# A change to a kernel

A Trainium2 kernel in raw Bass. Each change is traced through the code before it is run; then its result is given, and at the end why.

## The inputs

From the reference program:

~~~python
kernel_name = 'mk_decoder_postln_d1_seqx_r4_9ef18f'
~~~

The reference program's inputs, by name, type and shape:

~~~text
x: float32 [16, 128, 256]
ctx_1024: float32 [16, 128, 256]
L0_attn_wq_lin: float32 [256, 256]
L0_attn_bq_lin: float32 [256]
L0_attn_wk_lin: float32 [256, 256]
L0_attn_bk_lin: float32 [256]
L0_attn_wv_lin: float32 [256, 256]
L0_attn_bv_lin: float32 [256]
L0_attn_wq_loc: float32 [256, 256]
L0_attn_bq_loc: float32 [256]
L0_attn_wk_loc: float32 [256, 256]
L0_attn_bk_loc: float32 [256]
L0_attn_wv_loc: float32 [256, 256]
L0_attn_bv_loc: float32 [256]
L0_attn_wo: float32 [256, 256]
L0_attn_bo: float32 [256]
L0_attn_wg1: float32 [768, 256]
L0_attn_bg1: float32 [256]
L0_attn_wg2: float32 [256, 256]
L0_attn_bg2: float32 [256]
L0_attn_rel_bias: float32 [129, 16]
L0_attn_ln_g: float32 [256]
L0_attn_ln_b: float32 [256]
L0_xattn_Wq: float32 [256, 256]
L0_xattn_Wk: float32 [256, 256]
L0_xattn_Wv: float32 [256, 256]
L0_xattn_Wo: float32 [256, 256]
L0_ffn_router_weight: float32 [32, 256]
L0_ffn_router_bias: float32 [32]
L0_ffn_gate_w: float32 [32, 128, 256]
L0_ffn_up_w: float32 [32, 128, 256]
L0_ffn_down_w: float32 [32, 256, 128]
L0_ffn_shared_gate_w: float32 [256, 256]
L0_ffn_shared_up_w: float32 [256, 256]
L0_ffn_shared_down_w: float32 [256, 256]
~~~

## The kernel

This version passes the check below. Parts that the changes do not touch are left out, as marked.

~~~python
from contextlib import ExitStack
import concourse.bass as bass
import numpy as np
from concourse import mybir
F32 = mybir.dt.float32
F16 = mybir.dt.float16
ALU = mybir.AluOpType
ACT = mybir.ActivationFunctionType
AX_X = mybir.AxisListType.X
U32 = mybir.dt.uint32
P = 128
D = 256
KT = D // P
NB = 16
NH = 16
HD = D // NH
HALF = 32
NG = 4
GH = NH // NG
LN_EPS = 1e-5
NE = 32
NGRP = 4
EG = NE // NGRP
TOPK = 4
EI = 128
EW = 6 * EI
# ... lines 27 to 32 stand in the diff
BLOCKS = CAP // P
NDEST = NB * P * TOPK
RW = D + 2
PAD_DEST = 1 << 20
PAD = -3e38
# ... lines 38 to 44 stand in the diff
W1COLS = 2816
# ... lines 46 to 55 left out
W_PIECES = [(0, c * WCHUNK, WCHUNK) for c in (*FIRST_PIECES, *range(NPROJ, W1COLS // WCHUNK))] + [(1, c, 228) for c in range(0, W2COLS, 228)]
# ... lines 57 to 60 left out
def wait(eng, sem, value):
    if not isinstance(value, int) or value > 0:
        eng.wait_ge(sem, value)
def live(n, count=NB):
    return 0 <= n < count
def pair_done(n):
    return live(n) and n % 2 == 1
def unrolled(lag, step, count=NB):
    for i in range(count + lag):
        step(i, i % 2, i // 2)
class Turns:
    def __init__(self, orders, lags, reads, emptied, counts={}, every={}):
        self.orders, self.lags, self.reads, self.emptied, self.counts, self.every = orders, lags, reads, emptied, counts, every
    def wait(self, pe, use, n):
        i = n + self.lags[use]
        for order in self.orders:
            k = order.index(use) if use in order else 0
            while use in order and i + k // len(order) >= 0:
                k -= 1
                prev = order[k % len(order)]
                tile = i + k // len(order) - self.lags[prev]
                each = self.every.get(prev, 1)
                if 0 <= tile < self.counts.get(prev, NB) and (tile + 1) % each == 0:
                    pe.wait_ge(self.emptied[prev], self.reads.get(prev, 1) * (tile + 1) // each)
                    break
def decoder_kernel(nc, x, ctx_t, wcat, vecs, rowvecs, rel_bias, consts, masks, experts, rbias_d, out):
    es = ExitStack()
    with es:
        def sb(name, shape, dt=F32, st=es):
            return st.enter_context(nc.sbuf_tensor(name, shape, dt))
        stage_sems = []
        def sem(name):
            stage_sems.append(nc.alloc_semaphore(name=name))
            return stage_sems[-1]
        banks = [es.enter_context(nc.psum_tensor(f"bank{i}", [P, 512], F32)) for i in range(8)]
        xs = sb("xs", [P, NB, D])
        hT = sb("hT", [P, NB, 2, KT, P], F16)
        w2_hi = sb("w2_hi", [P, KT, W2COLS], F16)
        w2_lo = sb("w2_lo", [P, KT, W2COLS], F16)
        ident = sb("ident", [P, P])
        par = sb("par", [P, 2])
# ... lines 102 to 107 stand in the diff
        rel_in = sem("rel_in")
        w_in = [sem(f"w_in{c}") for c in range(WB)]
        w_hi_done = sem("w_hi_done")
        w_lo_done, w_lo_late = sem("w_lo_done"), sem("w_lo_late")
# ... lines 112 to 123 stand in the diff
            w_hi = s1("w_hi", [P, KT, W1COLS], F16)
# ... lines 125 to 128 left out
            rows = s1("rows", [P, 4 * D])
# ... lines 130 to 219 left out
                def _(sp):
                    def piece(c):
                        t, col, width = W_PIECES[c]
                        wait_split(sp, c - WB)
                        sp.dma_start(wst[:, c % WB, :, 0:width], w_tiles[:, :, t * W1COLS + col:t * W1COLS + col + width]).then_inc(w_in[c % WB], 16)
                    sp.dma_start(xs[:, 0], x_tiles[:, 0]).then_inc(x_first, 16)
                    sp.dma_start(ident[:], consts[:, 0:P]).then_inc(const_in, 16)
                    sp.dma_start(vec[:], vecs).then_inc(const_in, 16)
                    sp.dma_start(par[:], masks).then_inc(const_in, 16)
                    sp.dma_start(xs[:, 1:4, :], x_tiles[:, 1:4, :]).then_inc(x_in[0], 16)
                    for c in range(3, NPROJ):
                        piece(c)
                    sp.dma_start(xs[:, 4:8, :], x_tiles[:, 4:8, :]).then_inc(x_in[1], 16)
                    sp.dma_start(rows[:], rowvecs.rearrange("(a n) -> a n", a=1).broadcast_to([P, 4 * D])
                                 ).then_inc(rows_in, 16)
                    sp.dma_start(rel[:].rearrange("p g h k -> p (g h k)"), rel_bias).then_inc(rel_in, 16)
                    for c in range(NPROJ, len(W_PIECES)):
                        piece(c)
                        if c in (8, 10):
                            k = {8: 2, 10: 3}[c]
                            sp.dma_start(xs[:, 4 * k:4 * k + 4, :], x_tiles[:, 4 * k:4 * k + 4, :]).then_inc(x_in[k], 16)
                    sp.wait_ge(pad_set, 3)
                    sp.dma_start(x_rows[NE * CAP:NE * CAP + P, :], padrow[:]).then_inc(padded, 16)
# ... lines 243 to 831 left out
        nc.clear_and_free_semaphores(stage_sems[lasting:])
        nc.all_engine_barrier()
        c = Shared()
        c.sem, c.banks, c.x_rows, c.y_rows = sem, banks, x_rows, y_rows
        c.xs, c.xT, c.w_hi, c.w_lo = xs, hT, w2_hi, w2_lo
        c.ident, c.par, c.neghalf = ident, par, neghalf
        c.tri, c.rbias = sb("tri", [P, P]), sb("rbias", [P, NE])
        c.ones = sb("ones", [P, P])
        c.we_hi, c.we_lo = ([sb(f"{name}{j}", [P, 1 + j // 4, NE * EI], F16) for j in range(5)] for name in ("we_hi", "we_lo"))
        c.first, c.count = sb("first", [P, NE]), sb("count", [P, NE])
# ... lines 842 to 854 stand in the diff
    done = [0]
    def link(instruction):
        done[0] += 1
        instruction.then_inc(sem, 1)
        eng.wait_ge(sem, per * n + done[0])
        assert done[0] <= per
    return link
def half(h, p, lag):
    return h + (p - lag) // 2
def cross_attention(nc, c, ctx_t, experts, consts, rbias_d, out):
    sem, banks, xs, w_hi, w_lo, ident, par, neghalf = c.sem, c.banks, c.xs, c.w_hi, c.w_lo, c.ident, c.par, c.neghalf
    ctx_tiles = ctx_t.rearrange("(k p) (b t) -> p k b t", p=P, t=P)
    shared = c
# ... lines 868 to 896 stand in the diff
        xrstd = s2("xrstd", [P, 2, 1])
        o_bank, shared_banks = banks[4], banks[0:4] + banks[5:8]
        o_heads = o_bank[:, 0:NH * (HD + 1)].rearrange("p (h d) -> p h d", h=NH)
        LAGS = {"TX": 6, "XPV": 3, "S0": 3, "S1": 3, "XT2": 5, "P3": 4, "CN": 7, "LG": 6, "XWO": 5, "S2": 3, "S3": 3, "P1": 3,
# ... lines 901 to 911 left out
        filled = {u: sem(f"xps_{u}") for u in LAGS}
        emptied = {u: x2_ready if u == "XWO" else sem(f"xrd_{u}") for u in LAGS}
# ... lines 914 to 962 left out
        xpv_ps, xpv_rec, xpv_rd = sem("xpv_ps"), sem("xpv_rec"), sem("xpv_rd")
# ... lines 964 to 966 left out
        spread = [sem(f"spread{k}") for k in range(RR)]
        score_step, group_step, pick_step, mask_step, weight_step = (sem(f"{name}_step") for name in ("score", "group", "pick", "mask", "weight"))
        place_step, slot_step, pay_step = sem("place_step"), sem("slot_step"), sem("pay_step")
        SCORE_STEPS, GROUP_STEPS, PICK_STEPS, MASK_STEPS, WEIGHT_STEPS = 3, 11, 5, 6, 5
        PLACE_STEPS, SLOT_STEPS, PAY_STEPS = 2, 5, 4
        def pair(parts, piece, n):
            return parts[piece][:, :, 2 * n * EI:(2 * n + 2) * EI]
        def arrived(piece):
# ... lines 975 to 991 stand in the diff
                def context(n):
                    if live(n):
                        wait(sp, clo_r, n - 1)
                        sp.dma_start(cst[:, n % 2], ctx_tiles[:, :, n]).then_inc(ctx_in[n % 2], 16)
                def expert(n, k):
                    if live(n):
                        wait(sp, we_lo_done[k], len(PIECES[k]) * n)
                        sp.dma_start(east[:, k], experts[:, n, k]).then_inc(we_in[k], 16)
                def spread_rows(n):
                    if live(n):
                        q = n % RR
                        sp.wait_ge(xhl_lo, n + 1)
                        wait(sp, shared.scattered[q], 16 * TOPK * (n // RR))
                        sp.dma_start(rows4[:, q, :, 0:D], xhl[:, n % 4].bitcast(U32).rearrange("p s d -> p (s d)").unsqueeze(1).to_broadcast([P, TOPK, D])
                                     ).then_inc(spread[q], 16)
                for i in range(NB + 7):
                    expert(i - 2, 0)
# ... lines 1009 to 1015 stand in the diff
                             (grep[:], PAD), (cand[:, :, NE:], PAD), (crep[:], PAD)):
                    pool.memset(t, v).then_inc(ones_set, 1)
                def c_low(n):
                    if live(n):
# ... lines 1020 to 1022 left out
                        pool.tensor_tensor(c_lo[:, n % 2], cst[:, n % 2], c_hi[:, n % 2], ALU.subtract).then_inc(clo_r, 1)
# ... lines 1024 to 1049 left out
                def scatter(n, k):
                    if live(n):
# ... lines 1052 to 1056 left out
                        pool.indirect_dma_start(shared.x_rows, bass.IndirectOffsetOnAxis(ap=slot_ix[:, n, k:k + 1], axis=0),
                                                rows4[:, q, k], None).then_inc(shared.scattered[q], 16)
                for i in range(NB + 10):
# ... lines 1060 to 1066 left out
                    xhl_low(i - 6)
# ... lines 1068 to 1073 stand in the diff
                def c_high(n):
                    if live(n):
# ... lines 1076 to 1078 left out
                        act.activation(c_hi[:, n % 2], cst[:, n % 2], ACT.Copy).then_inc(chi_r, 1)
# ... lines 1080 to 1158 left out
                for i in range(NB + 11):
# ... lines 1160 to 1179 left out
                    x1T_(i - 1)
# ... lines 1181 to 1187 stand in the diff
                dve.wait_ge(ones_set, 7)
                dve.tensor_copy(shared.count[:], shared.first[:]).then_inc(count_set, 1)
                dve.wait_ge(count_set, 1)
                def mins(n, g):
                    if live(n):
                        dve.wait_ge(xsc_ps[g], n + 1)
                        wait(dve, xsc_exp[g], n - 1)
                        dve.tensor_reduce(mnx[:, n % 2, g], sc_bank[g][:].rearrange("p (h k) -> p h k", h=GH), AX_X, ALU.min).then_inc(xmn_r[g], 1)
# ... lines 1196 to 1300 left out
                        link(dve.tensor_tensor(slots[:], room["CN"][:, 0:2 * NE].rearrange("p (s e) -> p s e", s=2),
                                               shared.count[:].unsqueeze(1).to_broadcast([P, 2, NE]), ALU.add))
                        dve.tensor_tensor(shared.count[:], room["CN"][:, 2 * NE:3 * NE], shared.count[:], ALU.add).then_inc(emptied["CN"], 1)
# ... lines 1304 to 1337 left out
                        dve.tensor_tensor(xs[:, 2 * n:2 * n + 2], room["SD"][:].rearrange("p (b d) -> p b d", b=2), xs[:, 2 * n:2 * n + 2], ALU.add
                                          ).then_inc(emptied["SD"], 1)
                for i in range(NB + 9):
# ... lines 1341 to 1365 left out
                    picks(i - 4)
# ... lines 1367 to 1372 stand in the diff
                pe.wait_ge(rc_in, 64)
                pe.wait_ge(id16_r, 1)
                W = (w_hi, w_lo)
                C = (c_hi, c_lo)
                def products(u, lhs, rhs, tiles, width, first=True):
                    for m in range(tiles):
                        t = 0
                        for x_, y_ in ((0, 0), (0, 1), (1, 0)):
                            for k in range(KT):
                                last = pe.matmul(room[u][:, m * width:(m + 1) * width], lhs(x_, k, m), rhs(y_, k, m),
                                                 start=first and t == 0, stop=t == 5)
                                t += 1
                    last.then_inc(filled[u], 1)
# ... lines 1386 to 1470 left out
                def counts(n):
                    if pair_done(n):
# ... lines 1473 to 1475 left out
                        for at, parts in ((0, ((shared.tri, 0),)), (NE, ((shared.tri, 1), (shared.ones, 0))), (2 * NE, ((shared.ones, 0), (shared.ones, 1)))):
                            for t, (sums, b) in enumerate(parts):
                                done = pe.matmul(CN[:, at:at + NE], sums[:], selc[:, b], start=t == 0, stop=t == len(parts) - 1)
                        done.then_inc(filled["CN"], 1)
                def sh_in(n, b):
                    if live(n, NCH):
                        wait_turn(pe, f"GU{b}", n)
                        for j, col in enumerate((C_SG, C_SU)):
                            for m in range(KT):
                                t = 0
                                for x_, y_ in ((0, 0), (1, 0), (0, 1)):
                                    for k in range(KT):
                                        done = pe.matmul(gate_up(b, j)[:, m], W[x_][:, k, col + m * P:col + (m + 1) * P], shared.xT[:, 2 * n + b, y_, k],
# ... lines 1489 to 1491 left out
                def sh_out(n):
                    if live(n, NCH):
                        H = (sh_hi, sh_lo)
# ... lines 1495 to 1497 left out
                for i in range(NB + 10):
# ... lines 1499 to 1517 left out
# ... lines 1518 to 1778 stand in the diff
# ... lines 1779 to 1781 left out
    aps = {n: nc.dram_tensor(f"in_{n}", v.shape, mybir.dt.from_np(v.dtype), kind="ExternalInput").ap() for n, v in arrays.items()}
# ... lines 1783 to 1786 left out
def host_arrays(a):
    L, X, F = "L0_attn_", "L0_xattn_", "L0_ffn_"
    wg1 = a[L + "wg1"]
    wcat = np.concatenate(
# ... lines 1791 to 1801 left out
    place = np.arange(P, dtype=np.float32)
# ... lines 1803 to 1805 left out
    consts = np.concatenate([eye, earlier, np.tile(first_row + 1, (P, 1)), place[:, None],
# ... lines 1807 to 1814 left out
~~~

## The check

Each version is built for the chip and then run in the instruction-level simulator with its race detector on. The run must end, and the outputs must be finite and agree with the reference within bounds. A version can fail by a data race, a semaphore race, a deadlock, NaN or inf, wrong values, a read of memory that it has not written, or a refusal by the build. The simulator fills memory that was never written with NaN and refuses most reads of bytes that still belong to an earlier tile. The race detector takes semaphore waits and drains, with what follows from them, as order. Queue order serves between TensorE's matmuls and transposes, except in the row-tile case below; on another engine it does not order a compute instruction's write after an earlier compute instruction's read, whatever the distance. It also counts as data races, when nothing orders them, two engines on one PSUM bank and 32-partition quadrant, reads included; two matmuls from different row tiles of one tiling mode into one bank and quadrant; and two Pool instructions in which different Q7 cores both read or both write the same 16 partitions, the cores being counted from each operand's start partition. A wait on an engine's compute instruction covers its earlier compute instructions. Most reads of SBUF or PSUM bytes last written under another tensor's name are refused, padding included.

## Change 1, to the kernel above

~~~diff
--- before.py
+++ after.py
@@ -27,6 +27,8 @@
 PIECES = ((0, 1, 2), (3, 4))
 NCH = NB // 2
 FIRST_SH = 17
+PAD_GROUPS = 4
+PADS_SP = 20
 ROUTE_SCALE = 2.5
 NT = NB * TOPK + NE
 CAP = NB * P + P
@@ -38,7 +40,7 @@
 TAKEN = 3e38
 QK_SCALE = float(HD) ** -0.5
 NEG = -1e30
-TAB_STEPS = 19
+TAB_STEPS = 20
 RR = 3
 C_KVLIN, C_VLOC, C_QLIN, C_QLOC, C_KLOC = 0, 512, 768, 1024, 1280
 C_WG1, C_WG2, C_WO = 1536, 2304, 2560
@@ -102,6 +104,12 @@
         vec = sb("vec", [P, NVEC])
         neghalf = sb("neghalf", [P, 1])
         padrow = sb("padrow", [P, RW], U32)
+        x_rows = nc.dram_tensor("x_rows", ((NE * BLOCKS + 1) * P, RW), U32, kind="Internal").ap()
+        y_rows = nc.dram_tensor("y_rows", (NDEST, D), F32, kind="Internal").ap()
+        x_tiles = x.rearrange("b p d -> p b d")
+        w_tiles = wcat.rearrange("(k p) c -> p k c", p=P)
+        padded = sem("padded")
+        lasting = len(stage_sems)
         x_in = [sem(f"x_in{c}") for c in range(4)]
         x_first = sem("x_first")
         const_in, rows_in = sem("const_in"), sem("rows_in")
@@ -112,12 +120,7 @@
         parq_ready, bo_ready = sem("parq_ready"), sem("bo_ready")
         setup = sem("setup")
         halfbg_ready = sem("halfbg_ready")
-        pad_set, padded = sem("pad_set"), sem("padded")
-        x_rows = nc.dram_tensor("x_rows", ((NE * BLOCKS + 1) * P, RW), U32, kind="Internal").ap()
-        y_rows = nc.dram_tensor("y_rows", (NDEST, D), F32, kind="Internal").ap()
-        x_tiles = x.rearrange("b p d -> p b d")
-        w_tiles = wcat.rearrange("(k p) c -> p k c", p=P)
-        lasting = len(stage_sems)
+        pad_set = sem("pad_set")
         with ExitStack() as st:
             def s1(name, shape, dt=F32):
                 return sb(name, shape, dt, st)
@@ -842,13 +845,9 @@
         c.ident16 = sb("ident16", [P, P], F16)
         c.padrow, c.padded = padrow, padded
         c.scattered = [sem(f"scattered{k}") for k in range(RR)]
-        c.fill_row, c.fill_r, c.filled = sb("fill_row", [P, NE], U32), sem("fill_r"), sem("filled")
-        kept = len(stage_sems)
+        c.fill_row, c.fill_r, c.filled = sb("fill_row", [P, NE], U32), sem("fill_r"), [sem(f"filled{k}") for k in range(PAD_GROUPS)]
+        c.known, c.k_in = sb("known", [P, 1 + NE]), sem("k_in")
         cross_attention(nc, c, ctx_t, experts, consts, rbias_d, out)
-        nc.all_engine_barrier()
-        nc.clear_and_free_semaphores(stage_sems[kept:])
-        nc.all_engine_barrier()
-        expert_layer(nc, c, consts, out)
 class Shared:
     pass
 def chain(eng, sem, per, n):
@@ -868,29 +867,33 @@
     with ExitStack() as st:
         def s2(name, shape, dt=F32):
             return st.enter_context(nc.sbuf_tensor(name, shape, dt))
-        cst = s2("cst", [P, 2, KT, P])
-        c_hi = s2("c_hi", [P, 2, KT, P], F16)
-        c_lo = s2("c_lo", [P, 2, KT, P], F16)
+        with ExitStack() as until_tiles:
+            def s2u(name, shape, dt=F32):
+                return until_tiles.enter_context(nc.sbuf_tensor(name, shape, dt))
+            cst = s2u("cst", [P, 2, KT, P])
+            c_hi = s2u("c_hi", [P, 2, KT, P], F16)
+            c_lo = s2u("c_lo", [P, 2, KT, P], F16)
+            xq_hi = s2u("xq_hi", [P, 2, KT, P], F16)
+            xq_lo = s2u("xq_lo", [P, 2, KT, P], F16)
+            xk_hi = s2u("xk_hi", [P, 2, KT, 2, P], F16)
+            xk_lo = s2u("xk_lo", [P, 2, KT, 2, P], F16)
+            xv_hi = s2u("xv_hi", [P, 2, NH, HD + 1], F16)
+            xv_lo = s2u("xv_lo", [P, 2, NH, HD + 1], F16)
+            scx = s2u("scx", [P, NG, GH, P])
+            pTx_hi = s2u("pTx_hi", [P, 2, GH, P], F16)
+            pTx_lo = s2u("pTx_lo", [P, 2, GH, P], F16)
+            ao = s2u("ao", [P, 2, D])
+            aox = s2u("aox", [P, 2, 2, D], F16)
+            aT = s2u("aT", [P, 2, 2, KT, P], F16)
+        layer = expert_layer(nc, c, st, consts, out)
         with ExitStack() as to_queries:
             x1 = to_queries.enter_context(nc.sbuf_tensor("x1", [P, 2, 2, D], F16))
             x1T = to_queries.enter_context(nc.sbuf_tensor("x1T", [P, 2, 2, KT, P], F16))
         shid = s2("shid", [P, 2, KT, P])
         sh_hi = s2("sh_hi", [P, 2, KT, P], F16)
         sh_lo = s2("sh_lo", [P, 2, KT, P], F16)
-        xq_hi = s2("xq_hi", [P, 2, KT, P], F16)
-        xq_lo = s2("xq_lo", [P, 2, KT, P], F16)
-        xk_hi = s2("xk_hi", [P, 2, KT, 2, P], F16)
-        xk_lo = s2("xk_lo", [P, 2, KT, 2, P], F16)
-        xv_hi = s2("xv_hi", [P, 2, NH, HD + 1], F16)
-        xv_lo = s2("xv_lo", [P, 2, NH, HD + 1], F16)
-        scx = s2("scx", [P, NG, GH, P])
         mnx = s2("mnx", [P, 2, NG, GH])
-        pTx_hi = s2("pTx_hi", [P, 2, GH, P], F16)
-        pTx_lo = s2("pTx_lo", [P, 2, GH, P], F16)
         rsx = s2("rsx", [P, 2, NH])
-        ao = s2("ao", [P, 2, D])
-        aox = s2("aox", [P, 2, 2, D], F16)
-        aT = s2("aT", [P, 2, 2, KT, P], F16)
         xstats = s2("xstats", [P, 2, 6])
         xmv = s2("xmv", [P, 2, 2])
         xvar = s2("xvar", [P, 2, 1])
@@ -975,17 +978,18 @@
             k = int(piece >= len(PIECES[0]))
             at = 2 * EI * (piece - k * len(PIECES[0]))
             return east[:, k, at:at + 2 * EI * (1 + piece // 4)].rearrange("p (h w) -> p h w", w=2 * EI)
-        def pad_rows(eng, kind, part):
+        def pad_rows(eng, kind, first, end):
             eng.wait_ge(shared.fill_r, 1)
             _, rows = nc.values_load_multi_w_load_instructions(
-                shared.fill_row[0:1, part * NE // 2:(part + 1) * NE // 2], engines=[kind], min_val=0, max_val=NE * CAP - P,
+                shared.fill_row[0:1, first:end], engines=[kind], min_val=0, max_val=NE * CAP - P,
                 skip_runtime_bounds_check_because="an expert's rows start at a multiple of CAP and are at most CAP - P")
-            for v in rows:
-                eng.dma_start(shared.x_rows[bass.ds(v, P), :], shared.padrow[:]).then_inc(shared.filled, 16)
+            for e, v in enumerate(rows, first):
+                eng.dma_start(shared.x_rows[bass.ds(v, P), :], shared.padrow[:]).then_inc(shared.filled[e * PAD_GROUPS // NE], 16)
         with nc.Block() as block:
             @block.sync
             def _(sp):
                 sp.dma_start(shared.tri[:], consts[:, P:2 * P]).then_inc(rc_in, 16)
+                sp.dma_start(shared.known[:], consts[:, 2 * P + NE:2 * P + 2 * NE + 1]).then_inc(shared.k_in, 16)
                 sp.dma_start(shared.first[:], consts[:, 2 * P:2 * P + NE]).then_inc(rc_in, 16)
                 sp.dma_start(dest_f[:].rearrange("p n k -> p (n k)"), consts[:, 2 * P + 2 * NE + 1:]).then_inc(rc_in, 16)
                 sp.dma_start(shared.rbias[:], rbias_d.rearrange("(a n) -> a n", a=1).broadcast_to([P, NE])).then_inc(rc_in, 16)
@@ -1009,7 +1013,9 @@
                     spread_rows(i - 7)
                     expert(i - 4, 1)
                     context(i)
-                pad_rows(sp, mybir.EngineType.SP, 0)
+                pad_rows(sp, mybir.EngineType.SP, 0, 16)
+                pad_rows(sp, mybir.EngineType.SP, 16, PADS_SP)
+                layer.on_sync(sp, lambda: sp.wait_ge(filled["GU1"], NCH))
             @block.gpsimd
             def _(pool):
                 for t, v in ((xv_hi[:, :, :, HD:HD + 1], 1.0), (xv_lo[:, :, :, HD:HD + 1], 0.0), (shared.ones[:], 1.0), (gsum[:, :, NGRP:], PAD),
@@ -1068,6 +1074,7 @@
                     x1_low(i)
                     ao_low(i - 5)
                     scatter(i - 9, 0)
+                layer.on_gpsimd(pool)
             @block.scalar
             def _(act):
                 act.activation(shared.ident16[:], ident[:], ACT.Copy).then_inc(id16_r, 1)
@@ -1181,7 +1188,10 @@
                     sh_gate(i - FIRST_SH - 1, 0)
                     xq_high(i - 2)
                     sh_gate(i - FIRST_SH - 1, 1)
-                pad_rows(act, mybir.EngineType.Activation, 1)
+                    if i >= NB + 7:
+                        e = PADS_SP + (i - NB - 7) * (NE - PADS_SP) // 4
+                        pad_rows(act, mybir.EngineType.Activation, e, e + (NE - PADS_SP) // 4)
+                layer.on_scalar(act)
             @block.vector
             def _(dve):
                 dve.wait_ge(rc_in, 64)
@@ -1367,6 +1377,9 @@
                     xk_low(i)
                     p_low(i - 1, 1)
                     chosen(i - 4)
+                    if i == NB + 4:
+                        layer.tables(dve)
+                layer.on_vector(dve)
             @block.tensor
             def _(pe):
                 pe.wait_ge(ones_set, 7)
@@ -1518,261 +1531,269 @@
                     q_proj(i - 1)
                     sh_in(i - FIRST_SH, 1)
                     weighted(i - 3, 0)
-def expert_layer(nc, c, consts, out):
+                for u in ("CN", "LG", "GU0", "GU1", "SD"):
+                    pe.wait_ge(emptied[u], {"CN": NB // 2, "LG": NB, "GU0": 2 * NCH, "GU1": 2 * NCH, "SD": NCH}[u])
+                pe.wait_ge(xpv_rd, NB)
+                layer.on_tensor(pe)
+def expert_layer(nc, c, st, consts, out):
     sem, banks, xs, W, ident, neghalf = c.sem, c.banks, c.xs, (c.w_hi, c.w_lo), c.ident, c.neghalf
     E = (c.we_hi, c.we_lo)
     U = 6
-    G = 20
+    G = 15
+    IX = 16
     YO = 8
     REGS = 16
+    L_IX = 2
     L_GT, L_GU, L_SILU, L_HI, L_DN, L_YO = 2, 4, 6, 7, 9, 10
     LAG3 = L_YO
     YS = 4
-    with ExitStack() as st:
-        def s3(name, shape, dt=F32):
-            return st.enter_context(nc.sbuf_tensor(name, shape, dt))
-        known = s3("known", [P, 1 + NE])
-        place = known[:, 0:1]
-        thr = s3("thr", [P, NB - 1])
-        over = s3("over", [P, NE, NB - 1])
-        PADC = NE // 2
-        cnt = s3("cnt", [P, NE])
-        ntile = s3("ntile", [P, NE])
-        cums = s3("cums", [P, 2, PADC + NE])
-        after = s3("after", [P, NE])
-        taken = s3("taken", [P, NE])
-        used = s3("used", [P, 1])
-        block = s3("block", [P, 1])
-        owner = s3("owner", [P, 1])
-        diag = s3("diag", [P, 2, P])
-        tile_e = s3("tile_e", [P, P], U32)
-        tile_row = s3("tile_row", [P, P], U32)
-        with ExitStack() as before_tail:
-            def s3t(name, shape, dt=F32):
-                return before_tail.enter_context(nc.sbuf_tensor(name, shape, dt))
-            xg = s3t("xg", [P, G, RW], U32)
-            yo = s3t("yo", [P, YO, D])
-            gT = s3t("gT", [P, U, 2, KT, P], F16)
-            eg = s3t("eg", [P, U, EI])
-            eh = s3t("eh", [P, U, EI])
-            eh_hi = s3t("eh_hi", [P, U, EI], F16)
-            eh_lo = s3t("eh_lo", [P, U, EI], F16)
-        yg = s3("yg", [P, YS, TOPK * D])
-        ypair = s3("ypair", [P, 2, 2 * D])
-        yquad = s3("yquad", [P, 2, D])
-        ysum = s3("ysum", [P, 4, D])
-        fin = s3("fin", [P, 4, D])
-        fstats = s3("fstats", [P, 2, 6])
-        fmv = s3("fmv", [P, 4, 2])
-        fvar = s3("fvar", [P, 2, 1])
-        frstd = s3("frstd", [P, 2, 1])
-        k_in = sem("k_in")
-        pads = sem("pads")
-        tab_step, tab_ps, tab_ready = sem("tab_step"), sem("tab_ps"), sem("tab_ready")
-        gathered = [sem(f"gathered{k}") for k in range(G)]
-        gt_ps, gt_r = sem("gt_ps"), sem("gt_r")
-        gu_ps, eg_r, eh_r, ehhi_r, ehlo_r = sem("gu_ps"), sem("eg_r"), sem("eh_r"), sem("ehhi_r"), sem("ehlo_r")
-        dn_ps, yo_r = sem("dn_ps"), sem("yo_r")
-        stored = [sem(f"stored{k}") for k in range(YO)]
-        y_in = [sem(f"y_in{k}") for k in range(YS)]
-        pair_r, quad_r, ysum_r = sem("pair_r"), sem("quad_r"), sem("ysum_r")
-        f_stat, f_mv, f_var, f_rstd, fin_r = sem("f_stat"), sem("f_mv"), sem("f_var"), sem("f_rstd"), sem("fin_r")
-        sent = [sem(f"sent{k}") for k in range(4)]
-        TAB_BANK = banks[4]
-        GT_BANK = [b[:].bitcast(F16)[:, 0:2 * D].rearrange("p (s k t) -> p s k t", s=2, k=KT) for b in banks[5:8]]
-        GU_BANK, DN_BANK = banks[0:3], banks[3:5]
-        def xg_word(dt, q, w):
-            return xg[:, q, D + w:D + w + 1].bitcast(dt)
-        with nc.Block() as block_:
-            @block_.sync
-            def _(sp):
-                sp.dma_start(known[:], consts[:, 2 * P + NE:2 * P + 2 * NE + 1]).then_inc(k_in, 16)
-                for q in range(RR):
-                    sp.wait_ge(c.scattered[q], 16 * TOPK * len(range(q, NB, RR)))
-                sp.wait_ge(c.padded, 16)
-                sp.wait_ge(c.filled, 16 * NE)
-                rows = [e * CAP for e in range(NE)]
-                for n in range(NT):
-                    if n == NE:
-                        sp.wait_ge(tab_ready, 2)
-                    if n >= NE and n % REGS == 0:
-                        _, rows = nc.values_load_multi_w_load_instructions(
-                            tile_row[0:1, n - NE:n - NE + REGS], engines=[mybir.EngineType.SP], min_val=0, max_val=NE * CAP,
-                            skip_runtime_bounds_check_because="the table's rows are at most NE * CAP")
-                    if n >= G:
-                        m = n - G
-                        sp.wait_ge(stored[m % YO], 16 * (m // YO + 1))
-                    sp.dma_start(xg[:, n % G], c.x_rows[bass.ds(rows[n % REGS] if n >= NE else rows[n], P), :]).then_inc(gathered[n % G], 16)
-                for q in range(YO):
-                    sp.wait_ge(stored[q], 16 * NT // YO)
-                for n in range(NB):
-                    wait(sp, pair_r, n - YS + 1)
-                    sp.dma_start(yg[:, n % YS], c.y_rows[n * P * TOPK:(n + 1) * P * TOPK, :].rearrange("(p k) d -> p (k d)", k=TOPK)
-                                 ).then_inc(y_in[n % YS], 16)
-                for p in range(4):
-                    sp.wait_ge(sent[p], 16 * NB // 4)
-            @block_.gpsimd
-            def _(pool):
-                pool.memset(cums[:, :, 0:PADC], 0.0).then_inc(pads, 1)
-                for n in range(NT):
-                    pool.wait_ge(yo_r, n + 1)
-                    pool.indirect_dma_start(c.y_rows, bass.IndirectOffsetOnAxis(ap=xg_word(U32, n % G, 0), axis=0),
-                                            yo[:, n % YO], None, bounds_check=NDEST - 1, oob_is_err=False).then_inc(stored[n % YO], 16)
-                def final(i, p, h):
-                    n = i
-                    if live(n):
-                        pool.wait_ge(y_in[n % YS], 16 * (n // YS + 1))
-                        wait(pool, quad_r, n - 1)
-                        pool.tensor_tensor(ypair[:, n % 2], yg[:, n % YS, 0:2 * D], yg[:, n % YS, 2 * D:4 * D], ALU.add).then_inc(pair_r, 1)
-                    n = i - 2
-                    if live(n):
-                        pool.wait_ge(f_var, n + 1)
-                        wait(pool, fin_r, n - 1)
-                        pool.tensor_tensor(frstd[:, n % 2], fvar[:, n % 2], neghalf[:], ALU.pow).then_inc(f_rstd, 1)
-                unrolled(2, final)
-            @block_.scalar
-            def _(act):
-                def tile(i, s, h):
-                    n = i - L_GT
-                    if live(n, NT):
-                        act.wait_ge(gt_ps, n + 1)
-                        wait(act, gu_ps, n - U + 1)
-                        act.activation(gT[:, n % U], GT_BANK[n % len(GT_BANK)], ACT.Copy).then_inc(gt_r, 1)
-                    n = i - L_HI
-                    if live(n, NT):
-                        act.wait_ge(eh_r, n + 1)
-                        wait(act, dn_ps, n - U + 1)
-                        act.activation(eh_hi[:, n % U], eh[:, n % U], ACT.Copy).then_inc(ehhi_r, 1)
-                    n = i - L_SILU
-                    if live(n, NT):
-                        act.wait_ge(gu_ps, n + 1)
-                        wait(act, eh_r, n - U + 1)
-                        act.activation(eg[:, n % U], GU_BANK[n % len(GU_BANK)][:, 0:EI], ACT.Silu).then_inc(eg_r, 1)
-                unrolled(LAG3, tile, NT)
-                for n in range(NB):
-                    act.wait_ge(fin_r, n + 1)
-                    act.dma_start(out[n], fin[:, n % 4]).then_inc(sent[n % 4], 16)
-            @block_.vector
-            def _(dve):
-                link = chain(dve, tab_step, TAB_STEPS, 0)
-                link(dve.tensor_tensor(cnt[:], c.count[:], c.first[:], ALU.subtract))
-                dve.wait_ge(k_in, 16)
-                dve.wait_ge(pads, 1)
-                link(dve.tensor_scalar(thr[:], known[:, 2:1 + NB], float(P), None, ALU.mult))
-                link(dve.tensor_tensor(over[:], cnt[:].unsqueeze(2).to_broadcast([P, NE, NB - 1]),
-                                       thr[:].unsqueeze(1).to_broadcast([P, NE, NB - 1]), ALU.is_gt))
-                link(dve.tensor_reduce(ntile[:], over[:], AX_X, ALU.add))
-                a, b = 0, 1
-                link(dve.tensor_copy(cums[:, a, PADC:], ntile[:]))
-                reach = 1
-                while reach < NE:
-                    link(dve.tensor_tensor(cums[:, b, PADC:], cums[:, a, PADC:], cums[:, a, PADC - reach:PADC + NE - reach], ALU.add))
-                    a, b = b, a
-                    reach *= 2
-                link(dve.tensor_scalar(after[:], cums[:, a, PADC:], place, None, ALU.is_le))
-                link(dve.tensor_reduce(owner[:], after[:], AX_X, ALU.add))
-                link(dve.scalar_tensor_tensor(taken[:], after[:], 1.0, ntile[:], ALU.mult, ALU.mult, accum_out=used[:]))
-                link(dve.scalar_tensor_tensor(block[:], owner[:], float(BLOCKS), place, ALU.mult, ALU.add))
-                link(dve.tensor_tensor(block[:], block[:], used[:], ALU.subtract))
-                link(dve.tensor_scalar(block[:], block[:], 1.0, float(NE * BLOCKS), ALU.add, ALU.min))
-                link(dve.tensor_scalar(owner[:], owner[:], float(NE - 1), None, ALU.min))
-                link(dve.tensor_scalar(diag[:, 0], ident[:], owner[:], None, ALU.mult))
-                link(dve.tensor_scalar(diag[:, 1], ident[:], block[:], None, ALU.mult))
+    def s3(name, shape, dt=F32):
+        return st.enter_context(nc.sbuf_tensor(name, shape, dt))
+    known = c.known
+    place = known[:, 0:1]
+    thr = s3("thr", [P, NB - 1])
+    over = s3("over", [P, NE, NB - 1])
+    PADC = NE // 2
+    cnt = s3("cnt", [P, NE])
+    ntile = s3("ntile", [P, NE])
+    cums = s3("cums", [P, 2, PADC + NE])
+    after = s3("after", [P, NE])
+    taken = s3("taken", [P, NE])
+    used = s3("used", [P, 1])
+    block = s3("block", [P, 1])
+    owner = s3("owner", [P, 1])
+    diag = s3("diag", [P, 2, P])
+    tile_e = s3("tile_e", [P, P], U32)
+    tile_row = s3("tile_row", [P, P], U32)
+    with ExitStack() as before_tail:
+        def s3t(name, shape, dt=F32):
+            return before_tail.enter_context(nc.sbuf_tensor(name, shape, dt))
+        ix = s3t("ix", [P, IX, 1], U32)
+        yo = s3t("yo", [P, YO, D])
+        gT = s3t("gT", [P, U, 2, KT, P], F16)
+        eg = s3t("eg", [P, U, EI])
+        eh = s3t("eh", [P, U, EI])
+        eh_hi = s3t("eh_hi", [P, U, EI], F16)
+        eh_lo = s3t("eh_lo", [P, U, EI], F16)
+    words = c.xT[:].rearrange("p n s k t -> p (n s k t)").bitcast(U32)
+    xg = words[:, 0:G * RW].rearrange("p (g w) -> p g w", g=G)
+    yg = words.bitcast(F32).rearrange("p (q d) -> p q d", q=YS)
+    ypair = s3("ypair", [P, 2, 2 * D])
+    yquad = s3("yquad", [P, 2, D])
+    ysum = s3("ysum", [P, 4, D])
+    fin = s3("fin", [P, 4, D])
+    fstats = s3("fstats", [P, 2, 6])
+    fmv = s3("fmv", [P, 4, 2])
+    fvar = s3("fvar", [P, 2, 1])
+    frstd = s3("frstd", [P, 2, 1])
+    tab_step, tab_ps, tab_ready = sem("tab_step"), sem("tab_ps"), sem("tab_ready")
+    gathered = [sem(f"gathered{k}") for k in range(G)]
+    gt_ps, gt_r = sem("gt_ps"), sem("gt_r")
+    gu_ps, eg_r, eh_r, ehhi_r, ehlo_r = sem("gu_ps"), sem("eg_r"), sem("eh_r"), sem("ehhi_r"), sem("ehlo_r")
+    dn_ps, yo_r = sem("dn_ps"), sem("yo_r")
+    stored = [sem(f"stored{k}") for k in range(YO)]
+    y_in = [sem(f"y_in{k}") for k in range(YS)]
+    pair_r, quad_r, ysum_r = sem("pair_r"), sem("quad_r"), sem("ysum_r")
+    f_stat, f_mv, f_var, f_rstd, fin_r = sem("f_stat"), sem("f_mv"), sem("f_var"), sem("f_rstd"), sem("fin_r")
+    sent = [sem(f"sent{k}") for k in range(4)]
+    TAB_BANK = banks[4]
+    GT_BANK = [b[:].bitcast(F16)[:, 0:2 * D].rearrange("p (s k t) -> p s k t", s=2, k=KT) for b in banks[5:8]]
+    GU_BANK, DN_BANK = banks[0:3], banks[3:5]
+    def xg_word(dt, q, w):
+        return xg[:, q, D + w:D + w + 1].bitcast(dt)
+    ix_r = sem("ix_r")
+    def on_sync(sp, dead):
+        dead()
+        for q in range(RR):
+            sp.wait_ge(c.scattered[q], 16 * TOPK * len(range(q, NB, RR)))
+        sp.wait_ge(c.padded, 16)
+        rows = [e * CAP for e in range(NE)]
+        for n in range(NT):
+            if n < NE and n % (NE // PAD_GROUPS) == 0:
+                sp.wait_ge(c.filled[n * PAD_GROUPS // NE], 16 * NE // PAD_GROUPS)
+            if n == NE:
+                sp.wait_ge(tab_ready, 2)
+            if n >= NE and n % REGS == 0:
+                _, rows = nc.values_load_multi_w_load_instructions(
+                    tile_row[0:1, n - NE:n - NE + REGS], engines=[mybir.EngineType.SP], min_val=0, max_val=NE * CAP,
+                    skip_runtime_bounds_check_because="the table's rows are at most NE * CAP")
+            wait(sp, yo_r, n - G + 1)
+            sp.dma_start(xg[:, n % G], c.x_rows[bass.ds(rows[n % REGS] if n >= NE else rows[n], P), :]).then_inc(gathered[n % G], 16)
+        for q in range(YO):
+            sp.wait_ge(stored[q], 16 * NT // YO)
+        for n in range(NB):
+            wait(sp, pair_r, n - YS + 1)
+            sp.dma_start(yg[:, n % YS], c.y_rows[n * P * TOPK:(n + 1) * P * TOPK, :].rearrange("(p k) d -> p (k d)", k=TOPK)
+                         ).then_inc(y_in[n % YS], 16)
+        for p in range(4):
+            sp.wait_ge(sent[p], 16 * NB // 4)
+    def on_gpsimd(pool):
+        for n in range(NT):
+            pool.wait_ge(yo_r, n + 1)
+            pool.wait_ge(ix_r, n + 1)
+            pool.indirect_dma_start(c.y_rows, bass.IndirectOffsetOnAxis(ap=ix[:, n % IX], axis=0),
+                                    yo[:, n % YO], None, bounds_check=NDEST - 1, oob_is_err=False).then_inc(stored[n % YO], 16)
+        def final(i, p, h):
+            n = i
+            if live(n):
+                pool.wait_ge(y_in[n % YS], 16 * (n // YS + 1))
+                wait(pool, quad_r, n - 1)
+                pool.tensor_tensor(ypair[:, n % 2], yg[:, n % YS, 0:2 * D], yg[:, n % YS, 2 * D:4 * D], ALU.add).then_inc(pair_r, 1)
+            n = i - 2
+            if live(n):
+                pool.wait_ge(f_var, n + 1)
+                wait(pool, fin_r, n - 1)
+                pool.tensor_tensor(frstd[:, n % 2], fvar[:, n % 2], neghalf[:], ALU.pow).then_inc(f_rstd, 1)
+        unrolled(2, final)
+    def on_scalar(act):
+        def tile(i, s, h):
+            n = i - L_GT
+            if live(n, NT):
+                act.wait_ge(gt_ps, n + 1)
+                wait(act, gu_ps, n - U + 1)
+                act.activation(gT[:, n % U], GT_BANK[n % len(GT_BANK)], ACT.Copy).then_inc(gt_r, 1)
+            n = i - L_HI
+            if live(n, NT):
+                act.wait_ge(eh_r, n + 1)
+                wait(act, dn_ps, n - U + 1)
+                act.activation(eh_hi[:, n % U], eh[:, n % U], ACT.Copy).then_inc(ehhi_r, 1)
+            n = i - L_SILU
+            if live(n, NT):
+                act.wait_ge(gu_ps, n + 1)
+                wait(act, eh_r, n - U + 1)
+                act.activation(eg[:, n % U], GU_BANK[n % len(GU_BANK)][:, 0:EI], ACT.Silu).then_inc(eg_r, 1)
+        unrolled(LAG3, tile, NT)
+        for n in range(NB):
+            act.wait_ge(fin_r, n + 1)
+            act.dma_start(out[n], fin[:, n % 4]).then_inc(sent[n % 4], 16)
+    def tables(dve):
+        link = chain(dve, tab_step, TAB_STEPS, 0)
+        link(dve.tensor_tensor(cnt[:], c.count[:], c.first[:], ALU.subtract))
+        dve.wait_ge(c.k_in, 16)
+        link(dve.memset(cums[:, :, 0:PADC], 0.0))
+        link(dve.tensor_scalar(thr[:], known[:, 2:1 + NB], float(P), None, ALU.mult))
+        link(dve.tensor_tensor(over[:], cnt[:].unsqueeze(2).to_broadcast([P, NE, NB - 1]),
+                               thr[:].unsqueeze(1).to_broadcast([P, NE, NB - 1]), ALU.is_gt))
+        link(dve.tensor_reduce(ntile[:], over[:], AX_X, ALU.add))
+        a, b = 0, 1
+        link(dve.tensor_copy(cums[:, a, PADC:], ntile[:]))
+        reach = 1
+        while reach < NE:
+            link(dve.tensor_tensor(cums[:, b, PADC:], cums[:, a, PADC:], cums[:, a, PADC - reach:PADC + NE - reach], ALU.add))
+            a, b = b, a
+            reach *= 2
+        link(dve.tensor_scalar(after[:], cums[:, a, PADC:], place, None, ALU.is_le))
+        link(dve.tensor_reduce(owner[:], after[:], AX_X, ALU.add))
+        link(dve.scalar_tensor_tensor(taken[:], after[:], 1.0, ntile[:], ALU.mult, ALU.mult, accum_out=used[:]))
+        link(dve.scalar_tensor_tensor(block[:], owner[:], float(BLOCKS), place, ALU.mult, ALU.add))
+        link(dve.tensor_tensor(block[:], block[:], used[:], ALU.subtract))
+        link(dve.tensor_scalar(block[:], block[:], 1.0, float(NE * BLOCKS), ALU.add, ALU.min))
+        link(dve.tensor_scalar(owner[:], owner[:], float(NE - 1), None, ALU.min))
+        link(dve.tensor_scalar(diag[:, 0], ident[:], owner[:], None, ALU.mult))
+        link(dve.tensor_scalar(diag[:, 1], ident[:], block[:], None, ALU.mult))
+    def on_vector(dve):
+        def tile(i, s, h):
+            if i == L_GU + 2:
                 dve.wait_ge(tab_ps, 1)
                 dve.tensor_scalar(tile_row[:], TAB_BANK[:, P:2 * P], float(P), None, ALU.mult).then_inc(tab_ready, 1)
                 dve.tensor_scalar(tile_e[:], TAB_BANK[:, 0:P], float(EI), None, ALU.mult).then_inc(tab_ready, 1)
-                def tile(i, s, h):
-                    n = i - L_YO
-                    if live(n, NT):
-                        dve.wait_ge(dn_ps, n + 1)
-                        wait(dve, stored[n % YO], 16 * (n // YO))
-                        dve.tensor_scalar(yo[:, n % YO], DN_BANK[n % 2][:, 0:D], xg_word(F32, n % G, 1), None, ALU.mult).then_inc(yo_r, 1)
-                    n = i - L_HI
-                    if live(n, NT):
-                        dve.wait_ge(ehhi_r, n + 1)
-                        wait(dve, dn_ps, n - U + 1)
-                        dve.tensor_tensor(eh_lo[:, n % U], eh[:, n % U], eh_hi[:, n % U], ALU.subtract).then_inc(ehlo_r, 1)
-                    n = i - L_SILU
-                    if live(n, NT):
-                        dve.wait_ge(eg_r, n + 1)
-                        wait(dve, ehlo_r, n - U + 1)
-                        dve.tensor_tensor(eh[:, n % U], GU_BANK[n % len(GU_BANK)][:, EI:2 * EI], eg[:, n % U], ALU.mult).then_inc(eh_r, 1)
-                unrolled(LAG3, tile, NT)
-                def final(i, p, h):
-                    n = i
-                    if live(n):
-                        dve.wait_ge(pair_r, n + 1)
-                        wait(dve, ysum_r, n - 1)
-                        dve.tensor_tensor(yquad[:, n % 2], ypair[:, n % 2, 0:D], ypair[:, n % 2, D:2 * D], ALU.add).then_inc(quad_r, 1)
-                        dve.wait_ge(quad_r, n + 1)
-                        wait(dve, fin_r, n - 3)
-                        dve.tensor_tensor(ysum[:, n % 4], yquad[:, n % 2], xs[:, n], ALU.add).then_inc(ysum_r, 1)
-                        dve.wait_ge(ysum_r, n + 1)
-                        wait(dve, f_mv, n - 1)
-                        dve.bn_stats(fstats[:, p], ysum[:, n % 4]).then_inc(f_stat, 1)
-                        dve.wait_ge(f_stat, n + 1)
-                        dve.bn_aggr(fmv[:, n % 4], fstats[:, p]).then_inc(f_mv, 1)
-                        dve.wait_ge(f_mv, n + 1)
-                        wait(dve, f_rstd, n - 1)
-                        dve.tensor_scalar(fvar[:, p], fmv[:, n % 4, 1:2], LN_EPS, None, ALU.add).then_inc(f_var, 1)
-                    n = i - 3
-                    if live(n):
-                        dve.wait_ge(f_rstd, n + 1)
-                        wait(dve, sent[n % 4], 16 * (n // 4))
-                        dve.tensor_scalar(fin[:, n % 4], ysum[:, n % 4], fmv[:, n % 4, 0:1], frstd[:, n % 2], ALU.subtract, ALU.mult
-                                          ).then_inc(fin_r, 1)
-                unrolled(3, final)
-            @block_.tensor
-            def _(pe):
-                def products(o, lhs, rhs, tiles, width):
-                    for m in range(tiles):
-                        t = 0
-                        for x_, y_ in ((0, 0), (0, 1), (1, 0)):
-                            for k in range(KT):
-                                done = pe.matmul(o[:, m * width:(m + 1) * width], lhs(x_, k, m), rhs(y_, k, m),
-                                                 start=t == 0, stop=t == 5)
-                                t += 1
-                    return done
-                owners = [e * EI for e in range(NE)]
-                def tile(i, s, h):
-                    if i == L_GU + 1:
-                        pe.wait_ge(tab_step, TAB_STEPS)
-                        pe.matmul(TAB_BANK[:, 0:2 * P], c.ones[:], diag[:].rearrange("p s t -> p (s t)"), start=True, stop=True).then_inc(tab_ps, 1)
-                    n = i - L_GU
-                    if live(n, NT):
-                        if n == NE:
-                            pe.wait_ge(tab_ready, 2)
-                        if n >= NE and n % REGS == 0:
-                            _, values = nc.values_load_multi_w_load_instructions(
-                                tile_e[0:1, n - NE:n - NE + REGS], engines=[mybir.EngineType.PE], min_val=0, max_val=(NE - 1) * EI,
-                                skip_runtime_bounds_check_because="the table's values are at most (NE - 1) * EI")
-                            owners.extend(values)
-                        e = owners[n]
-                        pe.wait_ge(gt_r, n + 1)
-                        wait(pe, eh_r, n - len(GU_BANK) + 1)
-                        products(GU_BANK[n % len(GU_BANK)], lambda s_, k, m: E[s_][m * KT + k][:, 0, bass.ds(e, EI)], lambda s_, k, m: gT[:, n % U, s_, k], 2, P).then_inc(gu_ps, 1)
-                    n = i
-                    if live(n, NT):
-                        pe.wait_ge(gathered[n % G], 16 * (n // G + 1))
-                        wait(pe, gt_r, n - len(GT_BANK) + 1)
-                        for part in range(2):
-                            for k in range(KT):
-                                done = pe.transpose(GT_BANK[n % len(GT_BANK)][:, part, k], xg[:].bitcast(F16)[:, n % G, (part * KT + k) * P:(part * KT + k + 1) * P],
-                                                    c.ident16[:])
-                        done.then_inc(gt_ps, 1)
-                    n = i - L_DN
-                    if live(n, NT):
-                        e = owners[n]
-                        H = (eh_hi, eh_lo)
-                        pe.wait_ge(ehlo_r, n + 1)
-                        wait(pe, yo_r, n - 1)
-                        if n == 1:
-                            pe.wait_ge(tab_ready, 2)
-                        for t, (x_, y_) in enumerate(((0, 0), (0, 1), (1, 0))):
-                            done = pe.matmul(DN_BANK[n % 2][:, 0:D].rearrange("p (h w) -> p h w", h=2), H[x_][:, n % U], E[y_][4][:, :, bass.ds(e, EI)],
-                                             start=t == 0, stop=t == 2)
-                        done.then_inc(dn_ps, 1)
-                unrolled(LAG3, tile, NT)
+            n = i - L_YO
+            if live(n, NT):
+                dve.wait_ge(dn_ps, n + 1)
+                wait(dve, stored[n % YO], 16 * (n // YO))
+                dve.tensor_scalar(yo[:, n % YO], DN_BANK[n % 2][:, 0:D], xg_word(F32, n % G, 1), None, ALU.mult).then_inc(yo_r, 1)
+            n = i - L_IX
+            if live(n, NT):
+                dve.wait_ge(gathered[n % G], 16 * (n // G + 1))
+                dve.tensor_copy(ix[:, n % IX], xg_word(U32, n % G, 0)).then_inc(ix_r, 1)
+            n = i - L_HI
+            if live(n, NT):
+                dve.wait_ge(ehhi_r, n + 1)
+                wait(dve, dn_ps, n - U + 1)
+                dve.tensor_tensor(eh_lo[:, n % U], eh[:, n % U], eh_hi[:, n % U], ALU.subtract).then_inc(ehlo_r, 1)
+            n = i - L_SILU
+            if live(n, NT):
+                dve.wait_ge(eg_r, n + 1)
+                wait(dve, ehlo_r, n - U + 1)
+                dve.tensor_tensor(eh[:, n % U], GU_BANK[n % len(GU_BANK)][:, EI:2 * EI], eg[:, n % U], ALU.mult).then_inc(eh_r, 1)
+        unrolled(LAG3, tile, NT)
+        def final(i, p, h):
+            n = i
+            if live(n):
+                dve.wait_ge(pair_r, n + 1)
+                wait(dve, ysum_r, n - 1)
+                dve.tensor_tensor(yquad[:, n % 2], ypair[:, n % 2, 0:D], ypair[:, n % 2, D:2 * D], ALU.add).then_inc(quad_r, 1)
+                dve.wait_ge(quad_r, n + 1)
+                wait(dve, fin_r, n - 3)
+                dve.tensor_tensor(ysum[:, n % 4], yquad[:, n % 2], xs[:, n], ALU.add).then_inc(ysum_r, 1)
+                dve.wait_ge(ysum_r, n + 1)
+                wait(dve, f_mv, n - 1)
+                dve.bn_stats(fstats[:, p], ysum[:, n % 4]).then_inc(f_stat, 1)
+                dve.wait_ge(f_stat, n + 1)
+                dve.bn_aggr(fmv[:, n % 4], fstats[:, p]).then_inc(f_mv, 1)
+                dve.wait_ge(f_mv, n + 1)
+                wait(dve, f_rstd, n - 1)
+                dve.tensor_scalar(fvar[:, p], fmv[:, n % 4, 1:2], LN_EPS, None, ALU.add).then_inc(f_var, 1)
+            n = i - 3
+            if live(n):
+                dve.wait_ge(f_rstd, n + 1)
+                wait(dve, sent[n % 4], 16 * (n // 4))
+                dve.tensor_scalar(fin[:, n % 4], ysum[:, n % 4], fmv[:, n % 4, 0:1], frstd[:, n % 2], ALU.subtract, ALU.mult
+                                  ).then_inc(fin_r, 1)
+        unrolled(3, final)
+    def on_tensor(pe):
+        def products(o, lhs, rhs, tiles, width):
+            for m in range(tiles):
+                t = 0
+                for x_, y_ in ((0, 0), (0, 1), (1, 0)):
+                    for k in range(KT):
+                        done = pe.matmul(o[:, m * width:(m + 1) * width], lhs(x_, k, m), rhs(y_, k, m),
+                                         start=t == 0, stop=t == 5)
+                        t += 1
+            return done
+        owners = [e * EI for e in range(NE)]
+        def tile(i, s, h):
+            if i == L_GU + 1:
+                pe.wait_ge(tab_step, TAB_STEPS)
+                pe.matmul(TAB_BANK[:, 0:2 * P], c.ones[:], diag[:].rearrange("p s t -> p (s t)"), start=True, stop=True).then_inc(tab_ps, 1)
+            n = i - L_GU
+            if live(n, NT):
+                if n == NE:
+                    pe.wait_ge(tab_ready, 2)
+                if n >= NE and n % REGS == 0:
+                    _, values = nc.values_load_multi_w_load_instructions(
+                        tile_e[0:1, n - NE:n - NE + REGS], engines=[mybir.EngineType.PE], min_val=0, max_val=(NE - 1) * EI,
+                        skip_runtime_bounds_check_because="the table's values are at most (NE - 1) * EI")
+                    owners.extend(values)
+                e = owners[n]
+                pe.wait_ge(gt_r, n + 1)
+                wait(pe, eh_r, n - len(GU_BANK) + 1)
+                products(GU_BANK[n % len(GU_BANK)], lambda s_, k, m: E[s_][m * KT + k][:, 0, bass.ds(e, EI)], lambda s_, k, m: gT[:, n % U, s_, k], 2, P).then_inc(gu_ps, 1)
+            n = i
+            if live(n, NT):
+                pe.wait_ge(gathered[n % G], 16 * (n // G + 1))
+                wait(pe, gt_r, n - len(GT_BANK) + 1)
+                for part in range(2):
+                    for k in range(KT):
+                        done = pe.transpose(GT_BANK[n % len(GT_BANK)][:, part, k], xg.bitcast(F16)[:, n % G, (part * KT + k) * P:(part * KT + k + 1) * P],
+                                            c.ident16[:])
+                done.then_inc(gt_ps, 1)
+            n = i - L_DN
+            if live(n, NT):
+                e = owners[n]
+                H = (eh_hi, eh_lo)
+                pe.wait_ge(ehlo_r, n + 1)
+                wait(pe, yo_r, n - 1)
+                if n == 1:
+                    pe.wait_ge(tab_ready, 2)
+                for t, (x_, y_) in enumerate(((0, 0), (0, 1), (1, 0))):
+                    done = pe.matmul(DN_BANK[n % 2][:, 0:D].rearrange("p (h w) -> p h w", h=2), H[x_][:, n % U], E[y_][4][:, :, bass.ds(e, EI)],
+                                     start=t == 0, stop=t == 2)
+                done.then_inc(dn_ps, 1)
+        unrolled(LAG3, tile, NT)
+    layer = Shared()
+    layer.on_sync, layer.on_gpsimd, layer.on_scalar, layer.on_vector, layer.on_tensor, layer.tables = on_sync, on_gpsimd, on_scalar, on_vector, on_tensor, tables
+    return layer
 def kernel(**inp):
     import concourse.bacc as bacc
     from concourse.bass_utils import run_bass_kernel_spmd
~~~

### Trace

1. Hunks in order.
 - Constants: PAD_GROUPS=4, PADS_SP=20, TAB_STEPS 19→20.
 - `x_rows`, `y_rows`, `padded` move ahead of `lasting`; `pad_set` falls among the cleared semaphores.
 - `filled` becomes four semaphores; `known` and `k_in` are allocated early. Two barriers and a clear go.
 - Attention tiles from `cst` to `aT` move into `until_tiles`. `expert_layer` then allocates in the attention's `st`, followed by `x1`, `shid`, `mnx` and the rest.
 - `pad_rows` takes ranges; SP gets 0..20, ScalarE 20..32.
 - The expert layer's five programs are called inside the attention block, and `tables` runs at DVE step NB+4.
 - `expert_layer`: G=15, `xg` and `yg` become views of hT, and a new `ix` ring is fed by DVE. Gathers now wait on `yo_r`.

2. Padding groups. Expert e increments `filled[e*4//32]`, so each group holds 8 experts and reaches 128. SP waits for `16 * NE // PAD_GROUPS` = 128 at n=0, 8, 16, 24. ScalarE: i=23 gives 20..23, i=24 gives 23..26, i=25 gives 26..29, i=26 gives 29..32; the loop has NB+11=27 trips, so all 32 are covered. This closes.

3. Table chain. Links: cnt, memset, thr, over, ntile, copy make 6; reach 1, 2, 4, 8, 16 add 5, giving 11; after, owner, taken, block, block, block, owner, diag, diag add 9. The total is 20 = TAB_STEPS, and PE waits for 20. The memset that was on Pool is now one link, so the removed `pads` wait is replaced. This closes.

4. hT as `xg`. hT is 16*2*2*128*2 = 16384 bytes per partition, or 4096 words. `xg` takes 15*258 = 3870 words, and `yg` 4*1024 = 4096. Both fit, under the same tensor's name. Are old readers of hT finished? `dead` waits `filled["GU1"]` ≥ 8; the printed `sh_in` reads `shared.xT[:, 2 * n + b, ...]` on PE, and its last tile with b=1 signals GU1. A wait on an engine's compute instruction covers its earlier compute instructions, so GU0's reads are covered too.

5. `xg` reuse. SP for gather n waits `yo_r` ≥ n-14, so tile n-15 has had its scale word read by DVE. The index word goes to `ix` at DVE step n+2, earlier on DVE than `yo` at n+10. PE's transposes precede through gt, gu, eh and dn. This closes on `wait(sp, yo_r, n - G + 1)`.

6. `ix` ring of 16. At DVE trip i=n+2, tile n's `ix` is written after `yo` for tile n-8, which waits `stored` of tile n-16. For n=16 that is `stored[0]` ≥ 16, so scatter 0 has finished with slot 0. Pool waits `ix_r` before using it. This closes.

7. Allocation order and lifetimes. Does closing `until_tiles` before the layer and the later s2 tensors exist leave live tiles overlapped? Sizes in bytes per partition, from the start of the scope:
 - cst 0–2048, c_hi and c_lo to 4096, xq_hi and xq_lo to 6144, xk_hi and xk_lo to 10240, xv_hi and xv_lo to 12416.
 - scx [P,4,4,128] F32 is 8192, to 20608.
 - pTx_hi to 22656, pTx_lo to 24704, ao to 26752, aox to 28800, aT to 30848.
 On scope exit those bytes are returned. That reuse is how `to_queries` works: x1 + x1T is 4096 bytes and shid + sh_hi + sh_lo is 4096 bytes.

8. What is then held by the layer for good (st, not `before_tail`): thr 60, over 1920, cnt 128, ntile 128, cums 384, after 128, taken 128, used, block and owner 12, diag 1024, tile_e and tile_row 1024: 4936. `before_tail` adds ix 64, yo 8192, gT 6144, eg and eh 6144, eh_hi and eh_lo 3072, that is 23616, but it closes and is given back before ypair. Then ypair 4096, yquad 2048, ysum 4096, fin 4096 and the small statistics 96: 14432. Total held: 19368. Small alignment padding would not bring this to 30848.

9. So x1 is allocated at about 19368, inside the range of tiles still in use by attention. x1 (2048) covers 19368–21416: the end of scx group 3 (18560–20608) and the start of pTx_hi. x1T covers 21416–23464: the rest of pTx_hi and part of pTx_lo. mnx, rsx and xstats follow in pTx_lo, and the next s2 tensors go on toward ao, aox and aT. Had yg (16384) stayed a persistent tensor, the total of 35752 would have cleared 30848; as a view of hT it does not.

10. Are these live together? Pool runs `x1_low(i)` and `ao_low(i - 5)` in one loop; ScalarE has `x1T_(i - 1)`; DVE has `p_low(i - 1, 1)` in the same loop as `xk_low(i)`. Thus x1 and x1T of a later tile are written while scx and pTx of earlier tiles are produced and consumed. For instance x1 slot 0 (19368–20392) is rewritten for a later tile, while scx group 3 of an earlier tile occupies those bytes until its readers finish.

11. Could some wait order them by accident? x1's slot can only be expected to wait for x1's own reader of tile n-2. The producer and reader lines of scx, pTx and x1 are left out, so the exact waits are not printed. Yet the slot protocol was written for separate bytes: x1 two tiles ahead has no need of the scores' readers, and scx's writers have no need of x1's. x1T for a later tile against pTx has the same lack. No added line in the attention body introduces any such wait.

12. The overlap of layer with attention that was intended: `tables` at DVE trip 20 writes 0–4936, over cst, c_hi, c_lo and part of xq_hi. By then DVE has handled selection counts of the last tiles, far downstream of the projections. The rest of the layer starts on PE after `xpv_rd` ≥ 16. That direction looks sound; the fault is the other one, attention's own tensors placed over each other.

13. Operand legality: `ix` is copied by VectorE from SBUF to SBUF at 4 bytes, and offsets for the indirect DMA are read from SBUF on Pool. `tab` PSUM conversion moves to trip 6; PE issues the table matmul at trip 5, so DVE's wait is met. PE needs `tab_ready` first at its n=1 down-projection, trip 10. No cycle shows.

14. Weighing. The certain defect is geometric: x1, x1T and their successors lie on scx and pTx while both are in use on several engines. What comes of it is unordered accesses by ScalarE, Pool, PE and DVE to the same SBUF bytes. A refused read under another tensor's name is the close second, since x1 can overwrite scx before its read; wrong values would come later. The forecast is a data race.

Verdict before the run: it fails with a data race (chance of passing: 10 in 100).

### Result

The version failed with a data race.

~~~text
RaceCondition: Single-core race (core 0)
WRITE(pTx_hi) without proper synchronization with prior op READ(x1T) which is PE instruction #3339, but this WRITE is only synchronized with PE instructions through #3322.
Prior Instruction I-15109 :  PE Matmult wait:S[xrd_XT]>=3 out=[dt.float32@bank6_set:[[512, 128], [1, 128]]] in=[dt.float16@x1T_set:[[1024, 128], [1, 128]], dt.float16@w2_hi_set:[[3648, 128], [1, 128]]] start_tensor_calc=True stop_tensor_calc=False tile_size=(128, 128) tile_position=(0, 0) 
Current Instruction I-10082 : ACT Activation wait:S[xps_P0]>=1 out=[dt.float16@pTx_hi_set:[[1024, 128], [1, 512]]] in=[dt.float32@bank0_set:[[512, 128], [1, 512]], 0, 1, 0] func=ActivationFunctionType.Copy  update:S[xpThi_r0]++1
~~~

## Trying a fix

Steps 9 to 11 found it: `x1T` at about 21416 meets `pTx_hi`, 20608–22656. The current ScalarE write I-10082 waits `xps_P0`, which orders PE only through #3322; the prior matmul I-15109, reading `x1T`, is #3339. Attention's tensors must start above all 30848 bytes.

~~~diff
--- before.py
+++ after.py
@@ -886,5 +886,7 @@
             aox = s2u("aox", [P, 2, 2, D], F16)
             aT = s2u("aT", [P, 2, 2, KT, P], F16)
-        layer = expert_layer(nc, c, st, consts, out)
+        with ExitStack() as over_tiles:
+            layer = expert_layer(nc, c, over_tiles, consts, out)
+        s2("until_room", [P, 30848 // 4])
         with ExitStack() as to_queries:
             x1 = to_queries.enter_context(nc.sbuf_tensor("x1", [P, 2, 2, D], F16))
~~~

The layer still lies over the `until_tiles` bytes, its peak being about 28552, and `until_room` then holds all 30848 bytes, so `x1`, `x1T` and later tensors clear both. Attention's top returns to about its old height plus the 132 bytes of `known`, so space should suffice. The risk is a second race hidden so far, where `tables` or the layer's tiles cover attention tiles whose waits are left out. That weighs less than the closed overlap. Chance of passing: 70 in 100.

The patched version passed the check.

The pass confirms that the overlap was the fault, and the check found no second race; it was not run on a chip. The patch cures it and adds no wait: `until_room` sets the released bytes aside, and the layer's overlay is kept. "Attention's tensors must start above" is too strong: sharing no bytes with live tiles suffices. The message also does not credit #3322 to the `xps_P0` wait. 30848 is fixed by hand.

## Why change 1 failed

The message supplies the rule: a write needs synchronization with an earlier read of the same bytes by another engine. A wait for the PSUM data being copied does not order that copy after a later matmul's read of a different tensor. Before the change `pTx_hi` was a plain `s2` tensor with its own bytes for the whole stage, and `x1T` did not lie on them.

A chip could be harmed too (not run): ACT could overwrite `x1T` while PE still reads it, and the Trainium skill's architecture page calls unsynchronized access to the same memory a real hazard.

The trace in hindsight. Steps 7 to 9 decided it. One detail of step 12 is false: `tables` does not write 0 to 4,936. Counted packed, its last tensor, `diag`, ends at 3,912; `tile_e` and `tile_row`, at 3,912 to 4,936, are written later in `on_vector`. So `tables` reaches `cst`, `c_hi` and part of `c_lo`, but not `xq_hi`, and the forecast does not depend on it. In step 1, `x_rows`, `y_rows` and `padded` already stood before `lasting`; what changes is that `lasting` is now taken ahead of the other semaphores. Step 9's exact addresses assume packed, last-in-first-out allocation. Steps 10 and 11 rested on left-out producer and reader lines; the message settles the missing order for one pair. Step 12's "looks sound" also leaned on unprinted lines. The patched version keeps the layer over the `until_tiles` bytes, the hT views, the `ix` ring and the 20 table links, so the check accepts those.

To carry over. When a scope is closed early so that a later phase may reuse its SBUF bytes, list every tensor allocated after the close, and add up sizes to see whether any tensor still used beside the old ones falls inside the released range.
